# A change to a kernel

A Trainium2 kernel in raw Bass. Each change is traced through the code before it is run; then its result is given, and at the end why.

## The inputs

From the reference program:

~~~python
kernel_name = 'mk_prb_d1_jaxref_r4_4f3c0f'
~~~

The reference program's inputs, by name, type and shape:

~~~text
L0_attn_x: float32 [8, 1024, 256]
L0_attn_Wq: float32 [256, 256]
L0_attn_Wk: float32 [256, 256]
L0_attn_Wv: float32 [256, 256]
L0_attn_Eq: float32 [129, 16]
L0_attn_Ek: float32 [129, 16]
L0_attn_Ev: float32 [129, 16]
L0_ffn_w_router: float32 [256, 8]
L0_ffn_wi: float32 [8, 256, 1024]
L0_ffn_wo: float32 [8, 1024, 256]
~~~

## The kernel

This version passes the check below. Parts that the changes do not touch are left out, as marked.

~~~python
from contextlib import ExitStack
import concourse.bass as bass
import concourse.mybir as mybir
import numpy as np
F32, BF16 = mybir.dt.float32, mybir.dt.bfloat16
ALU, ACT, AX = mybir.AluOpType, mybir.ActivationFunctionType, mybir.AxisListType
P = 128
B, S, D = 8, 1024, 256
H, HD = 16, 16
NT = S // P
DH = D // P
E, CAP, F = 8, 128, 1024
FT = F // P
MAXD = 64
NH = B * H
GH = 4
NG = NH // GH
SLOTS = 6
# ... lines 19 to 24 stand in the diff
EPS = 1e-5
Q_SLOTS = (0, 0, 0, 1, 1, 2)
K_SLOTS = (2, 0, 1, 0, 1, 0)
Q128, Q0, K128, K0 = range(4)
def ge(eng, s, value):
    if not (isinstance(value, int) and value <= 0):
        eng.wait_ge(s, value)
def turns(eng, n, body):
    body(0)
    with eng.Fori(1, n) as k:
        body(k)
def dram(nc, name, shape, dt, kind="Internal"):
    return nc.dram_tensor(name, shape, dt, kind=kind).ap()
class Scratch:
    def __init__(self, nc):
        self.opnd = dram(nc, "opnd", (4, SLOTS, B, D, S), BF16)
        self.vals = dram(nc, "vals", (NH, P, NT, 2, VW), F32)
        self.pos = dram(nc, "pos", (B, P, NT * E), F32)
# ... lines 43 to 49 stand in the diff
        self.skew = dram(nc, "skew", (4, P, NT, 2 * P), F32)
        self.prow = dram(nc, "prow", (8, P, WIN), F32)
def tables_phase(nc, sem, i, scr):
    with ExitStack() as ctx:
        sb = lambda n, s, d=F32: ctx.enter_context(nc.sbuf_tensor(n, s, d))
        NX, NU = P + 1, 3 * P
        ekx, eqx = sb("t_ekx", [KR, NX]), sb("t_eqx", [KR, NX])
        equ = sb("t_equ", [KR, NU])
        cols = sb("t_cols", [KR, 4])
        evx, ev128, ev0 = sb("t_evx", [P, HD]), sb("t_ev128", [P, HD]), sb("t_ev0", [P, HD])
# ... lines 60 to 71 left out
        tv = sb("t_tv", [P, 2, VW])
        zero = sb("t_zero", [P, NT * 2 * P])
        pc = ctx.enter_context(nc.psum_tensor("t_pc", [P, 512], F32))
        loaded, zeroed, prod_ready, const_ready = sem("t_loaded"), sem("t_zeroed"), sem("t_prod"), sem("t_const")
        tables_ready, stored = sem("t_ready"), sem("t_stored")
        with nc.Block() as block:
            @block.sync
            def _(sp):
                for dst, src in ((ekx, i["ekx"]), (eqx, i["eqx"]), (equ, i["equ"]), (cols, i["eqk_cols"][0:KR]),
                                 (evx, i["evx"]), (ev128, i["ev_rows"][:, 0, 0:HD]), (ev0, i["ev_rows"][:, 1, 0:HD]),
# ... lines 82 to 84 left out
                for n in range(4):
                    sp.dma_start(scr.skew[n].rearrange("p t n -> p (t n)"), zero[:]).then_inc(stored, 16)
                sp.wait_ge(tables_ready, 1)
                sp.dma_start(scr.tabq[0:KR, :], outq[:]).then_inc(stored, 16)
                sp.dma_start(scr.tabq[KR:QR, :].rearrange("(a r) n -> a r n", a=1), cpart[:]).then_inc(stored, 16)
                sp.dma_start(scr.tabk.rearrange("c k n -> k c n"), outk[:].rearrange("k (c n) -> k c n", c=2)).then_inc(stored, 16)
                sp.dma_start(scr.tabv.rearrange("c p n -> p c n"), tv[:]).then_inc(stored, 16)
                sp.wait_ge(stored, 16 * 8)
            @block.tensor
            def _(pe):
                pe.wait_ge(prod_ready, 1)
                nc.tensor.matmul(pc[0:1, 0:NX], ones[0:HD, :], prod[0:HD, :], start=True, stop=True).then_inc(const_ready, 1)
            @block.vector
            def _(dve):
# ... lines 99 to 103 left out
                dve.drain()
# ... lines 105 to 111 left out
                dve.drain()
# ... lines 113 to 116 left out
                dve.drain()
                v.tensor_tensor(prod[:, 0:P], prod[:, 0:P], tq[:, 0:P], ALU.mult)
                v.tensor_tensor(prod[:, P:NX], negd[:], diff[:, 1:2], ALU.mult).then_inc(prod_ready, 1)
                def split(src, n, marks3, out):
                    dve.drain()
                    v.tensor_copy(hi[:, 0:n], src)
                    dve.drain()
                    v.tensor_tensor(rest[:, 0:n], src, hi[:, 0:n], ALU.subtract)
                    dve.drain()
                    v.tensor_copy(mid[:, 0:n], rest[:, 0:n])
                    dve.drain()
                    v.tensor_tensor(lo[:, 0:n], rest[:, 0:n], mid[:, 0:n], ALU.subtract)
                    v.tensor_scalar(mix[:, 0:n], hi[:, 0:n], marks3[:, 0:1], None, ALU.mult)
                    dve.drain()
                    v.scalar_tensor_tensor(rest[:, 0:n], mid[:, 0:n], marks3[:, 1:2], mix[:, 0:n], ALU.mult, ALU.add)
                    dve.drain()
# ... lines 133 to 137 left out
                dve.drain()
                v.tensor_copy(cpart[:, 0, :], crow[:])
                dve.drain()
                v.tensor_tensor(crest[:], crow[:], cpart[:, 0, :], ALU.subtract)
                dve.drain()
                v.tensor_copy(cpart[:, 1, :], crest[:])
                dve.drain()
                v.tensor_tensor(cpart[:, 2, :], crest[:], cpart[:, 1, :], ALU.subtract)
                dve.drain()
                dve.sem_inc(tables_ready, 1)
def tokens_phase(nc, sem, i, scr):
    with ExitStack() as ctx:
        sb = lambda n, s, d=F32: ctx.enter_context(nc.sbuf_tensor(n, s, d))
        xt, xn = sb("a_x", [P, NT, D]), sb("a_xn", [P, NT, D])
# ... lines 152 to 154 left out
        ident = sb("a_ident", [P, P])
# ... lines 156 to 166 left out
        lmax, lsub, lexp, prob = (sb(f"a_{n}", [P, NT, E]) for n in ("lmax", "lsub", "lexp", "prob"))
# ... lines 168 to 182 left out
        lg_done, lsub_ready, exp_ready = (sem(f"a_{n}") for n in ("lg", "lsubr", "expr"))
# ... lines 184 to 191 left out
        with nc.Block() as block:
            @block.sync
            def _(sp):
# ... lines 195 to 203 left out
                def body(b):
# ... lines 205 to 209 left out
                    sp.dma_start(scr.pos[b], pos[:]).then_inc(pos_out, 16)
                    sp.dma_start(scr.prob[b], prob[:].rearrange("p t e -> p (t e)")).then_inc(pos_out, 16)
# ... lines 212 to 214 left out
                    for u, (_, op, h) in enumerate(units):
                        ge(sp, lo_ready, NUN * b + u + 1)
                        sp.sem_inc(carrier, 1)
                        for c in range(2):
                            dst = scr.opnd[op + c].rearrange("s b e n -> b e s n")[b, h * P:(h + 1) * P]
                            slots = Q_SLOTS if op == Q128 else K_SLOTS
                            for part, src in enumerate((hi, mid, lo)):
                                at = [s for s in range(SLOTS) if slots[s] == part]
                                step = at[1] - at[0] if len(at) > 1 else 1
                                sp.dma_start(dst[:, at[0]:at[-1] + 1:step, :],
                                             src[:, c:c + 1, :].to_broadcast([P, len(at), S])).then_inc(parts_out, 16)
# ... lines 226 to 230 left out
                sp.wait_ge(pos_out, 32 * B)
                sp.wait_ge(vals_out, 16 * B)
                sp.wait_ge(parts_out, 96 * NUN * B)
                sp.wait_ge(ein_out, 32 * B)
            @block.tensor
            def _(pe):
# ... lines 237 to 239 left out
                def body(b):
                    ge(pe, xn_ready, b + 1)
                    ge(pe, in_evac, 4 * b)
                    for h in range(DH):
                        for half in range(2):
                            for n in range(4):
                                last = t.transpose(big[2 * h + half][:, n * P:(n + 1) * P],
                                                   xn[:, 4 * half + n, h * P:(h + 1) * P], ident[:])
                            last.then_inc(t_done, 1)
                    ge(pe, t_evac, 4 * (b + 1))
                    ge(pe, pos_ready, b)
                    for n in range(NT):
                        for h in range(DH):
                            last = t.matmul(prt[:, n * E:(n + 1) * E], xnT[:, h, n * P:(n + 1) * P], wr[:, h, :],
                                            start=h == 0, stop=h == DH - 1)
                    last.then_inc(lg_done, 1)
                    for n in range(NT):
# ... lines 257 to 260 left out
                        for h in range(DH):
                            last = t.matmul(pproj[n % 2][:, 0:D], xnT[:, h, n * P:(n + 1) * P], wv[:, h, :],
                                            start=h == 0, stop=h == DH - 1)
                        last.then_inc(v_done, 1)
                    for u, (w, _, eh) in enumerate(units):
# ... lines 266 to 269 left out
                        for half in range(2):
                            for h in range(DH):
                                last = t.matmul(pproj[half][:], w[:, h, eh * P:(eh + 1) * P],
                                                xnT[:, h, half * 512:(half + 1) * 512], start=h == 0, stop=h == DH - 1)
                        last.then_inc(pr_done, 1)
                        if u == 0:
# ... lines 276 to 278 left out
                            for k in range(2 * NT - 1):
                                n = 2 * NT - 1 - k
                                last = t.matmul(prt[:, (k + 1) * E:2 * NT * E], tri[:, P:2 * P],
                                                pickb[:, k:k + 1, :].to_broadcast([P, n, E]),
                                                start=False, stop=k == 2 * NT - 2)
                            last.then_inc(rank_done, 1)
                    for n in range(NT):
                        ge(pe, disp_ready, NT * b + n + 1)
                        for h in range(DH):
                            for half in range(2):
                                last = t.matmul(big[2 * h + half][:], xn[:, n, h * P:(h + 1) * P],
                                                disp[:, n % 2, half * 512:(half + 1) * 512],
                                                start=n == 0, stop=n == NT - 1)
                        last.then_inc(disp_used, 1)
                turns(pe, B, body)
            @block.scalar
            def _(act):
                a = nc.scalar
                def body(b):
                    ge(act, var_ready, b + 1)
                    a.activation(std[:], std[:], ACT.Sqrt).then_inc(std_ready, 1)
                    for k in range(4):
                        ge(act, t_done, 4 * b + k + 1)
                        a.copy(xnT[:, k // 2, (k % 2) * 512:(k % 2 + 1) * 512], big[k][:]).then_inc(t_evac, 1)
                    ge(act, lsub_ready, b + 1)
                    a.activation(lexp[:], lsub[:], ACT.Exp).then_inc(exp_ready, 1)
                    for u in range(NUN):
                        ge(act, proj_ready, NUN * b + u + 1)
                        ge(act, parts_out, 96 * (NUN * b + u))
                        a.copy(hi[:], proj[:]).then_inc(hi_ready, 1)
                        ge(act, rest_ready, NUN * b + u + 1)
                        a.copy(mid[:], rest[:]).then_inc(mid_ready, 1)
                    ge(act, ein_out, 32 * b)
                    ge(act, disp_used, NT * (b + 1))
                    for k in range(4):
                        a.copy(ein[:, k // 2, (k % 2) * 512:(k % 2 + 1) * 512], big[k][:]).then_inc(in_evac, 1)
# ... lines 315 to 325 left out
            def _(dve):
# ... lines 327 to 330 left out
                row = lambda ap: ap[:].rearrange("p (t a) -> p t a", a=1).to_broadcast([P, NT, E])
                ie = iota_e[:].rearrange("p (t e) -> p t e", e=E)
                def body(b):
# ... lines 334 to 336 left out
                    dve.drain()
                    for n in range(NT):
                        v.bn_aggr(mv[:, n, :], stats[:, n, :])
                    dve.drain()
                    v.tensor_scalar(std[:], mv[:, :, 1], EPS, None, ALU.add).then_inc(var_ready, 1)
                    ge(dve, std_ready, b + 1)
                    v.reciprocal(rstd[:], std[:])
                    dve.drain()
# ... lines 345 to 350 left out
                    lg = prt[:, 0:NT * E].rearrange("p (t e) -> p t e", e=E)
                    v.tensor_reduce(red[:], lg, AX.X, ALU.max)
                    dve.drain()
                    v.tensor_tensor(lsub[:], lg, row(red), ALU.subtract).then_inc(lsub_ready, 1)
                    ge(dve, exp_ready, b + 1)
                    v.tensor_reduce(rsum[:], lexp[:], AX.X, ALU.add)
                    dve.drain()
                    v.reciprocal(rsum[:], rsum[:])
                    dve.drain()
                    ge(dve, pos_out, 32 * b)
                    v.tensor_tensor(prob[:], lexp[:], row(rsum), ALU.mult)
                    dve.drain()
                    for k in range(2):
                        src = prob if k == 0 else left
                        v.tensor_reduce(red[:], src[:], AX.X, ALU.max)
                        dve.drain()
                        v.tensor_tensor(same[:], src[:], row(red), ALU.is_equal)
                        dve.drain()
                        v.scalar_tensor_tensor(cand[:], same[:], -float(E), ie, ALU.mult, ALU.add)
                        dve.drain()
                        v.tensor_reduce(red[:], cand[:], AX.X, ALU.min)
                        dve.drain()
                        v.tensor_scalar(red[:], red[:], float(E), None, ALU.add)
                        dve.drain()
                        v.tensor_tensor(pick[:, k], ie, row(red), ALU.is_equal)
                        dve.drain()
                        if k == 0:
                            v.scalar_tensor_tensor(left[:], pick[:, 0], -4.0, prob[:], ALU.mult, ALU.add)
                            dve.drain()
# ... lines 380 to 388 left out
                    for u, (_, op, _) in enumerate(units):
# ... lines 390 to 399 left out
                        if u == 1:
# ... lines 401 to 403 left out
                            dve.drain()
                            v.scalar_tensor_tensor(pos[:], prk[:, 0, :], -1.0, prk[:, 1, :], ALU.add, ALU.add).then_inc(pos_ready, 1)
                    dve.drain()
# ... lines 407 to 414 left out
def experts_phase(nc, sem, i, scr):
    GC = B * CAP
    with ExitStack() as ctx:
        sb = lambda n, s, d=F32: ctx.enter_context(nc.sbuf_tensor(n, s, d))
# ... lines 419 to 423 left out
        ph = [ctx.enter_context(nc.psum_tensor(f"e_ph{n}", [P, 512], F32)) for n in range(4)]
        po = [ctx.enter_context(nc.psum_tensor(f"e_po{n}", [P, 512], F32)) for n in range(4)]
        e_in = [sem("e_in0"), sem("e_in1")]
        h_done, h_ready, o_done, o_ready, res_out = (sem(f"e_{n}") for n in ("hd", "hr", "od", "or", "ro"))
        UH, UO = 2 * FT, B
        with nc.Block() as block:
            @block.sync
            def _(sp):
                def load(e, s):
                    for h in range(DH):
                        sp.dma_start(wi[s][:, h, :], i["wi"][e, h * P:(h + 1) * P, :]).then_inc(e_in[s], 16)
                        sp.dma_start(xin[s][:, h, :], scr.ein[e, h].rearrange("p b c -> p (b c)")).then_inc(e_in[s], 16)
# ... lines 436 to 440 left out
                def store(e):
                    ge(sp, o_ready, UO * (e + 1))
                    sp.dma_start(scr.eout.rearrange("b c e d -> e c b d")[e], res[:]).then_inc(res_out, 16)
# ... lines 444 to 452 left out
            def _(pe):
                t = nc.tensor
                def body(pair):
                    for s in range(2):
                        e = 2 * pair + s
                        ge(pe, e_in[s], 96 * (pair + 1))
                        for f in range(FT):
                            for half in range(2):
                                k = 2 * f + half
                                if k >= 4:
                                    ge(pe, h_ready, UH * e + k - 3)
                                for h in range(DH):
                                    last = t.matmul(ph[k % 4][:], wi[s][:, h, f * P:(f + 1) * P],
                                                    xin[s][:, h, half * 512:(half + 1) * 512],
                                                    start=h == 0, stop=h == DH - 1)
                                last.then_inc(h_done, 1)
                        ge(pe, h_ready, UH * (e + 1))
                        for g in range(B):
                            ge(pe, o_ready, UO * e + max(0, g - 3))
                            for f in range(FT):
                                last = t.matmul(po[g % 4][:, 0:D], hid[:, f, g * CAP:(g + 1) * CAP], wo[s][:, f, :],
                                                start=f == 0, stop=f == FT - 1)
                            last.then_inc(o_done, 1)
# ... lines 476 to 483 left out
                                             ACT.Gelu_apprx_tanh).then_inc(h_ready, 1)
                turns(act, E, body)
            @block.vector
            def _(dve):
                def body(e):
                    ge(dve, res_out, 16 * e)
                    for g in range(B):
# ... lines 491 to 499 stand in the diff
RQ_W = 16
NCH = WIN // RQ_W
def attend_phase(nc, sem, i, scr):
    with ExitStack() as ctx:
        sb = lambda n, s, d=F32: ctx.enter_context(nc.sbuf_tensor(n, s, d))
        k128 = sb("d_k128", [KR, 2, GH, S + 2 * PAD], BF16)
        q128 = sb("d_q128", [QR, 2, GH, S], BF16)
        k0, q0 = sb("d_k0", [KR, 2, S], BF16), sb("d_q0", [KR, 2, S], BF16)
        vals = sb("d_vals", [P, 2, NT, 2, VW])
# ... lines 509 to 526 stand in the diff
        group_in = sem("d_group_in")
        head_in = [sem(f"d_head_in{n}") for n in range(2)]
        val_in = [sem(f"d_val_in{n}") for n in range(2)]
        ql_done, ql_ready = sem("d_ql_done"), sem("d_ql_ready")
        skew_out = [sem(f"d_skew_out{n}") for n in range(GH)]
        skew_in = sem("d_skew_in")
        rq_done, band_ready = sem("d_rq_done"), sem("d_band_ready")
        lg_done, lg_added, max_ready, prob_ready = (sem(f"d_{n}") for n in ("lgd", "lga", "maxr", "probr"))
        tp_done, tp_read, near_done, near_read = (sem(f"d_{n}") for n in ("tpd", "tpr", "neard", "nearr"))
        win_out = [sem(f"d_win_out{n}") for n in range(NR)]
        near_in = [sem(f"d_near_in{n}") for n in range(NR)]
        far_ready, pv_done, out_ready = (sem(f"d_{n}") for n in ("farr", "pvd", "outr"))
        out_stored = [sem(f"d_out_stored{n}") for n in range(2)]
        const_loads = [(ident[:], i["ident"]), (qmask[:], i["qmask"]), (fmask[:], i["fmask"]), (tabq[:], scr.tabq),
                       (tabk[:], scr.tabk.rearrange("c k n -> k c n")), (tabv[:], scr.tabv.rearrange("c p n -> p c n"))]
        def window(t):
            a, z = max(0, t * P - PAD), min(S, t * P + P + PAD)
            return a, z, a - (t * P - PAD)
        def opnd_rows(op, g, j):
            return bass.AP(scr.opnd.tensor, op * SLOTS * B * D * S + (GH * g + j) * (HD * S),
                           [[B * D * S, SLOTS], [S, HD], [1, S]])
        def over_groups(eng, main, prefetch):
            for n in range(ST):
# ... lines 550 to 563 stand in the diff
        with nc.Block() as block:
            @block.sync
            def _(sp):
                def load_group(g, par):
                    for j in range(GH):
                        sp.dma_start(q128[0:KR, par, j, :], opnd_rows(Q128, g, j)).then_inc(group_in, 16)
                        sp.dma_start(k128[:, par, j, PAD:PAD + S], opnd_rows(K128, g, j)).then_inc(group_in, 16)
# ... lines 571 to 573 left out
                def load_vals(g, j):
                    sp.dma_start(vals[:, j % 2].rearrange("p t c n -> p (t c n)"),
                                 scr.vals.rearrange("g p t c n -> g p (t c n)")[GH * g + j]).then_inc(val_in[j % 2], 16)
                def prefetch(g, n, par):
                    if n == 0:
                        ge(sp, lg_done, ST * (g - 1))
                        load_group(g, par)
                    for j in range(GH):
                        at = -(-NT * (j + 1) // QL_PER_STEP) + 1
                        if n == at:
                            sp.wait_ge(ql_ready, QL_STEPS * g + at - 1)
                            sp.dma_start(scr.skew[j][:, :, 0:P], qlin[:, j % 2]).then_inc(skew_out[j], 16)
                        if n == at + 1:
                            ge(sp, lg_added, ST * (g - 1))
                            sp.wait_ge(skew_out[j], 16 * (g + 1))
                            for k in range(4):
                                src = bass.AP(scr.skew.tensor, (j * P + 32 * k) * NT * 2 * P,
# ... lines 591 to 603 stand in the diff
                            sp.wait_ge(near_in[n % NR], 16 * (ST // NR * g + n // NR - 1))
                            sp.sem_inc(carrier, 1)
                        sp.wait_ge(prob_ready, ST * g + n + 1)
                        sp.dma_start(scr.prow[n % NT], prob[:, n % NR, (n % NT) * P:(n % NT) * P + WIN]
                                     ).then_inc(win_out[n % NR], 16)
                    k = lag(g, n, 1)
                    if k is not None:
                        ge(sp, near_done, ST * g + k - NR + 1)
                        sp.sem_inc(carrier, 1)
                        sp.wait_ge(win_out[k % NR], 16 * (ST // NR * g + k // NR + 1))
# ... lines 614 to 624 stand in the diff
                load_vals(0, 0)
# ... lines 626 to 632 stand in the diff
                def prefetch(g, n, par):
                    tiles = range(QL_PER_STEP * n, min(ST, QL_PER_STEP * (n + 1)))
                    k = n - RQ_FROM
                    if tiles or 0 <= k < NCH:
                        ge(pe, ql_ready, QL_STEPS * g + min(n, QL_STEPS))
                        ge(pe, band_ready, NCH * g + max(0, k))
                    if n == 0:
                        pe.wait_ge(group_in, 2 * GH * 16 * (g + 1))
                    for q in tiles:
                        last = t.matmul(ql[:, q % QL_PER_STEP, :], q128[:, par, q // NT, (q % NT) * P:(q % NT + 1) * P], tabq[:],
                                        start=True, stop=True)
                    if tiles:
                        last.then_inc(ql_done, 1)
                    if 0 <= k < NCH:
                        for a in range(RQ_W):
                            w = RQ_W * k + a
                            keys = k128[:, par].rearrange("k h (t c) -> k h t c", c=P)[:, :, w // P:w // P + NT, w % P]
# ... lines 650 to 656 stand in the diff
                            pe.wait_ge(head_in[j % 2], 32 * (2 * g + j // 2 + 1))
                        ge(pe, prob_ready, ST * g + n - 1)
                        split = row * P + PAD
                        for a, z in ((0, min(split, 512)), (512, split), (split, 512), (max(split, 512), S)):
                            if z > a:
                                base0 = a >= split
                                q = q0[:, j % 2, :] if base0 else q128[0:KR, par, j, :]
                                keys = k0[:, j % 2, a:z] if base0 else k128[:, par, j, PAD + a:PAD + z]
                                last = t.matmul(lg[n % 2][:, a:z], q[:, row * P:(row + 1) * P], keys, start=True, stop=True)
                        last.then_inc(lg_done, 1)
                    k = lag(g, n, LT)
                    if k is not None:
                        pe.wait_ge(prob_ready, ST * g + k + 1)
                        for half in range(2):
                            ge(pe, tp_read, 2 * (ST * g + k) + half - 1)
                            if half == 0:
                                ge(pe, near_read, ST * g + k - 2)
                            for a in range(4):
                                c0 = PAD + (4 * half + a) * P
                                last = t.transpose(tp[half][:, a * P:(a + 1) * P], prob[:, k % NR, c0:c0 + P], ident[:])
# ... lines 677 to 694 stand in the diff
                        pe.wait_ge(tp_read, 2 * (ST * g + min(n - LT, ST - 1)) + 1)
                        t.transpose(tp[0][:, 0:P], near[:, k % NR, :], ident[:]).then_inc(near_done, 1)
                pe.wait_ge(consts, 16 * len(const_loads))
                pe.wait_ge(cleared, 1)
                over_groups(pe, main, prefetch)
# ... lines 700 to 712 stand in the diff
                        ge(act, win_out[n % NR], 16 * (ST // NR * g + n // NR))
                        act.wait_ge(max_ready, ST * g + n + 1)
                        a.activation(prob[:, n % NR, PAD:PAD + S], lg[n % 2][:], ACT.Exp,
# ... lines 716 to 734 stand in the diff
                        else:
                            ge(pool, far_ready, ST * g + k)
                            p.tensor_tensor(farm[:], probT[:, slot, row - 1:row + 1, :], fmask[:], ALU.mult)
                            pool.drain()
                            p.tensor_tensor(far[:, slot, :], farm[:, 0, :], farm[:, 1, :], ALU.add).then_inc(far_ready, 1)
                pool.wait_ge(consts, 16 * len(const_loads))
                over_groups(pool, main, lambda g, n, par: None)
            @block.vector
            def _(dve):
                v = nc.vector
                def prefetch(g, n, par):
# ... lines 746 to 748 left out
                    for q in tiles:
                        j, row = q // NT, q % NT
                        if row == 0:
                            ge(dve, skew_out[(j - 2) % GH], 16 * (g + 1) if j >= 2 else 16 * g)
                        ins = v.scalar_tensor_tensor(qlin[:, j % 2, row, :], qmask[:], ql[:, q % QL_PER_STEP, P:P + 1],
                                                     ql[:, q % QL_PER_STEP, 0:P], ALU.mult, ALU.add)
                    if tiles:
                        ins.then_inc(ql_ready, 1)
                    k = n - RQ_FROM
                    if 0 <= k < NCH:
                        if k == 0:
                            dve.wait_ge(skew_in, 16 * 4 * GH * (g + 1))
# ... lines 761 to 767 stand in the diff
                        a, z, at = window(n % NT)
                        dve.wait_ge(lg_done, ST * g + n + 1)
                        v.tensor_tensor(lg[n % 2][:, a:z], lg[n % 2][:, a:z],
# ... lines 771 to 790 stand in the diff
                over_groups(dve, main, prefetch)
# ... lines 792 to 805 stand in the diff
        stored = sem("c_stored")
        with nc.Block() as block:
            @block.sync
            def _(sp):
                def load(b, s):
                    for dst, src in ((eo, scr.eout.rearrange("b c e d -> b c (e d)")), (pos, scr.pos), (prob, scr.prob)):
                        sp.dma_start(dst[:, s], src[b]).then_inc(b_in[s], 16)
# ... lines 813 to 820 stand in the diff
                load(1, 1)
                def store(b, s):
                    sp.wait_ge(res_ready, NT * (b + 1))
                    sp.dma_start(y.rearrange("b (t p) d -> b p t d", p=P)[b], res[:, s]).then_inc(stored, 16)
                def body(pair):
                    for s in range(2):
                        store(2 * pair + s, s)
                        load(2 * pair + s + 2, s)
                turns(sp, B // 2 - 1, body)
                store(B - 2, 0)
                store(B - 1, 1)
                sp.wait_ge(stored, 16 * B)
            @block.tensor
            def _(pe):
                t = nc.tensor
                pe.wait_ge(consts, 32)
                def body(pair):
# ... lines 838 to 843 stand in the diff
                                bank = tp[2 * (n % 2) + half]
                                if n >= 2:
                                    ge(pe, tp_read, 2 * (NT * b + n - 2) + half + 1)
                                for a in range(4):
                                    last = t.transpose(bank[:, a * P:(a + 1) * P], comb[:, n % 2, 4 * half + a, :], ident[:])
                                last.then_inc(tp_done, 1)
                            ge(pe, tp_read, 2 * (NT * b + n + 1))
                            ge(pe, res_ready, NT * b + max(0, n - 1))
                            for e in range(E):
                                last = t.matmul(po[n % 2][:, 0:D], combT[:, n % 2, e, :], eo[:, s, e * D:(e + 1) * D],
                                                start=e == 0, stop=e == E - 1)
                            last.then_inc(o_done, 1)
                turns(pe, B // 2, body)
            @block.scalar
            def _(act):
                def body(b):
                    for n in range(NT):
                        for half in range(2):
                            ge(act, tp_done, 2 * (NT * b + n) + half + 1)
                            if half == 0:
                                ge(act, o_done, NT * b + max(0, n - 1))
                            nc.scalar.copy(combT[:, n % 2, 4 * half:4 * half + 4, :].rearrange("p a c -> p (a c)"),
                                           tp[2 * (n % 2) + half][:]).then_inc(tp_read, 1)
                turns(act, B, body)
            @block.vector
            def _(dve):
                v = nc.vector
                dve.wait_ge(consts, 32)
                def body(pair):
                    for s in range(2):
# ... lines 874 to 882 stand in the diff
                            for e in range(E):
                                k = n * E + e
                                ins = v.tensor_scalar(comb[:, n % 2, e, :], iota_c[:], pos[:, s, k:k + 1],
                                                      prob[:, s, k:k + 1], ALU.is_equal, ALU.mult)
                            ins.then_inc(comb_ready, 1)
                        spread(0)
                        for n in range(NT):
# ... lines 890 to 892 left out
                            v.tensor_tensor(res[:, s, n, :], po[n % 2][:, 0:D], base[:, s, n, :], ALU.add).then_inc(res_ready, 1)
                turns(dve, B // 2, body)
def build(nc, ins, y, upto=5):
    with ExitStack() as ctx:
        sem = lambda name: ctx.enter_context(nc.semaphore(name))
        scr = Scratch(nc)
        tables_phase(nc, sem, ins, scr)
        tokens_phase(nc, sem, ins, scr)
        if upto > 2:
            experts_phase(nc, sem, ins, scr)
        if upto > 3:
            attend_phase(nc, sem, ins, scr)
        if upto > 4:
            combine_phase(nc, sem, ins, scr, y)
def layouts(x, Wq, Wk, Wv, Eq, Ek, Ev, wr, wi, wo):
# ... lines 908 to 912 left out
    head_rows = lambda a: np.tile(a, H)
# ... lines 914 to 949 left out
~~~

## The check

Each version is built for the chip and then run in the instruction-level simulator with its race detector on. The run must end, and the outputs must be finite and agree with the reference within bounds. A version can fail by a data race, a semaphore race, a deadlock, NaN or inf, wrong values, a read of memory that it has not written, or a refusal by the build. The simulator fills memory that was never written with NaN and refuses most reads of bytes that still belong to an earlier tile.

## Change 1, to the kernel above

~~~diff
--- before.py
+++ after.py
@@ -19,6 +19,9 @@
 KR = SLOTS * HD
 QR = KR + 3
 VW = HD + 1
+QD = 4
+CG = P // QD
+NQH = NT // QD
 WIN = 2 * P
 PAD = 64
 SCALE = 1.0 / HD ** 0.5
@@ -43,7 +46,7 @@
         self.prob = dram(nc, "prob", (B, P, NT * E), F32)
         self.ein = dram(nc, "ein", (E, DH, P, B, CAP), F32)
         self.eout = dram(nc, "eout", (B, CAP, E, D), F32)
-        self.attn = dram(nc, "attn", (NH, P, NT * HD), F32)
+        self.attn = dram(nc, "attn", (NH, NQH, P, P), F32)
         self.tabq = dram(nc, "tabq", (QR, P + 1), BF16)
         self.tabk = dram(nc, "tabk", (2, KR, 3 * P), BF16)
         self.tabv = dram(nc, "tabv", (2, P, VW), F32)
@@ -491,9 +494,13 @@
                         ge(dve, o_done, UO * e + g + 1)
                         nc.vector.tensor_copy(res[:, g, :], po[g % 4][:, 0:D]).then_inc(o_ready, 1)
                 turns(dve, E, body)
-LT, LU, LP = 2, 4, 5
+LT, LU, LP = 2, 4, 6
 NR = 4
+NP = 2 * QD
 ST = GH * NT
+NQ = ST // QD
+END = ST + LP + 1
+QUAD_STEPS = ((0, 1, 2), (3, 4, "far"), (5, 6), (7, "near"))
 QL_PER_STEP = 3
 QL_STEPS = -(-ST // QL_PER_STEP)
 RQ_FROM = 14
@@ -509,18 +516,17 @@
         band = sb("d_band", [P, 2, GH, NT, WIN])
         qlin = sb("d_qlin", [P, 2, NT, P])
         prob = sb("d_prob", [P, NR, S + 2 * PAD])
-        probT = sb("d_probT", [P, NR, NT, P])
-        farm, far = sb("d_farm", [P, 2, P]), sb("d_far", [P, NR, P])
-        near, nearT = sb("d_near", [P, NR, P]), sb("d_nearT", [P, 2, P])
+        probT = sb("d_probT", [P, NP, NT, P])
+        farm, far = sb("d_farm", [P, 2, P]), sb("d_far", [P, NP, P])
+        near, nearT = sb("d_near", [P, NR, P]), sb("d_nearT", [P, NP, P])
         nmax = sb("d_nmax", [P, NR])
-        rz, out = sb("d_rz", [P, 2, NT]), sb("d_out", [P, 2, NT, HD])
+        out = sb("d_out", [P, 2, P])
         ident, qmask, fmask = sb("d_ident", [P, P]), sb("d_qmask", [P, P]), sb("d_fmask", [P, 2, P])
         tabq, tabk, tabv = sb("d_tabq", [QR, P + 1], BF16), sb("d_tabk", [KR, 2, 3 * P], BF16), sb("d_tabv", [P, 2, VW])
         lg = [ctx.enter_context(nc.psum_tensor(f"d_lg{n}", [P, S], F32)) for n in range(2)]
         tp = [ctx.enter_context(nc.psum_tensor(f"d_tp{n}", [P, 512], F32)) for n in range(2)]
         po = ctx.enter_context(nc.psum_tensor("d_po", [P, 512], F32))
         pk = ctx.enter_context(nc.psum_tensor("d_pk", [P, 512], F32))
-        o = po[:, 0:NT * VW].rearrange("p (t v) -> p t v", t=NT)
         ql = pk[:, 0:QL_PER_STEP * (P + 1)].rearrange("p (k x) -> p k x", k=QL_PER_STEP)
         consts, cleared = sem("d_consts"), sem("d_cleared")
         carrier = sem("d_carrier")
@@ -550,14 +556,14 @@
                 prefetch(0, n, 0)
             def steps(g, par):
                 for n in range(ST):
-                    main(g, n, par, ST)
+                    main(g, n, par)
                     prefetch(g + 1, n, 1 - par)
             steps(0, 0)
             with eng.Fori(0, (NG - 2) // 2) as pair:
                 steps(2 * pair + 1, 1)
                 steps(2 * pair + 2, 0)
-            for n in range(ST + LP + 2):
-                main(NG - 1, n, 1, ST + LP + 2)
+            for n in range(END):
+                main(NG - 1, n, 1)
         def lag(g, n, by):
             k = n - by
             return None if k >= ST or (isinstance(g, int) and g == 0 and k < 0) else k
@@ -591,13 +597,14 @@
                                               [[NT * 2 * P - 1, 32], [2 * P, NT], [1, P + 32]])
                                 sp.dma_start(band[32 * k:32 * k + 32, par, j, :, 32 * k:32 * k + P + 32],
                                              src).then_inc(skew_in, 16)
-                def main(g, n, par, end):
+                def main(g, n, par):
                     j = n // NT
-                    if n < ST and n % NT == 0 and not (end > ST and j == GH - 1):
+                    more = n < ST and not (isinstance(g, int) and g == NG - 1 and j == GH - 1)
+                    if more and n % NT == 0:
                         ge(sp, lg_done, ST * g + n)
                         load_head(g + (j + 1) // GH, (j + 1) % GH)
-                    if n < ST and n % NT == LP and not (end > ST and j == GH - 1):
-                        ge(sp, pv_done, ST * g + NT * j)
+                    if more and n % NT == LP:
+                        ge(sp, pv_done, NQ * g + NQH * j)
                         load_vals(g + (j + 1) // GH, (j + 1) % GH)
                     if n < ST:
                         if not (isinstance(g, int) and g == 0 and n < NT):
@@ -614,11 +621,12 @@
                         src = bass.AP(scr.prow.tensor, (k % NT) * P * WIN, [[WIN + 1, P], [1, P]])
                         sp.dma_start(near[:, k % NR, :], src).then_inc(near_in[k % NR], 16)
                     k = lag(g, n, LP + 1)
-                    if k is not None and k % NT == NT - 1:
-                        sp.wait_ge(out_ready, GH * g + k // NT + 1)
+                    if k is not None and k % QD == QD - 1:
+                        q = k // QD
+                        sp.wait_ge(out_ready, NQ * g + q + 1)
                         sp.sem_inc(carrier, 1)
-                        sp.dma_start(scr.attn[GH * g + k // NT], out[:, (k // NT) % 2].rearrange("p t d -> p (t d)")
-                                     ).then_inc(out_stored[(k // NT) % 2], 16)
+                        sp.dma_start(scr.attn.rearrange("h q p l -> (h q) p l")[NQ * g + q], out[:, q % 2]
+                                     ).then_inc(out_stored[q % 2], 16)
                 for dst, src in const_loads:
                     sp.dma_start(dst, src).then_inc(consts, 16)
                 load_head(0, 0)
@@ -626,7 +634,7 @@
                 sp.wait_ge(cleared, 1)
                 over_groups(sp, main, prefetch)
                 for k in range(2):
-                    sp.wait_ge(out_stored[k], 16 * NH // 2)
+                    sp.wait_ge(out_stored[k], 16 * NG * NQ // 2)
             @block.tensor
             def _(pe):
                 t = nc.tensor
@@ -650,7 +658,7 @@
                             last = t.matmul(pk[:, a * GH * NT:(a + 1) * GH * NT], tabk[:, w // P, WIN - w:WIN - w + P], keys,
                                             start=True, stop=True)
                         last.then_inc(rq_done, 1)
-                def main(g, n, par, end):
+                def main(g, n, par):
                     if n < ST:
                         j, row = n // NT, n % NT
                         if row == 0:
@@ -677,18 +685,31 @@
                             last.then_inc(tp_done, 1)
                     k = lag(g, n, LP)
                     if k is not None:
-                        row, hd = k % NT, k // NT
-                        if row == 0:
-                            ge(pe, out_ready, GH * g + hd)
-                            pe.wait_ge(val_in[hd % 2], 16 * (2 * g + hd // 2 + 1))
-                        pe.wait_ge(tp_read, 2 * (ST * g + k + 1))
-                        for a in range(NT):
-                            t.matmul(o[:, row, :], probT[:, k % NR, a, :], vals[:, hd % 2, a, 0 if a <= row - 2 else 1, :],
-                                     start=a == 0, stop=False)
-                        pe.wait_ge(far_ready, ST * g + k + 1)
-                        t.matmul(o[:, row, :], far[:, k % NR, :], tabv[:, 1, :], start=False, stop=False)
-                        pe.wait_ge(near_read, ST * g + k + 1)
-                        t.matmul(o[:, row, :], nearT[:, k % 2, :], tabv[:, 0, :], start=False, stop=True).then_inc(pv_done, 1)
+                        q, at = k // QD, k % QD
+                        hd = q // NQH
+                        if at == 0:
+                            ge(pe, out_ready, NQ * g + q)
+                            if q % NQH == 0:
+                                pe.wait_ge(val_in[hd % 2], 16 * (2 * g + hd // 2 + 1))
+                            pe.wait_ge(tp_read, 2 * (ST * g + QD * (q + 1)))
+                        for what in QUAD_STEPS[at]:
+                            if what == "far":
+                                pe.wait_ge(far_ready, ST * g + QD * (q + 1))
+                            if what == "near":
+                                pe.wait_ge(near_read, ST * g + QD * (q + 1))
+                            for c in range(QD):
+                                tile = QD * q + c
+                                if what == "far":
+                                    table, probs = tabv[:, 1, :], far[:, tile % NP, :]
+                                elif what == "near":
+                                    table, probs = tabv[:, 0, :], nearT[:, tile % NP, :]
+                                else:
+                                    base = 0 if what <= tile % NT - 2 else 1
+                                    table, probs = vals[:, hd % 2, what, base, :], probT[:, tile % NP, what, :]
+                                last = t.matmul(po[CG * c:CG * c + VW, 0:P], table, probs,
+                                                start=what == 0, stop=what == "near")
+                        if at == QD - 1:
+                            last.then_inc(pv_done, 1)
                     k = lag(g, n, LU)
                     if k is not None:
                         pe.wait_ge(near_in[k % NR], 16 * (ST // NR * g + k // NR + 1))
@@ -700,13 +721,13 @@
             @block.scalar
             def _(act):
                 a = nc.scalar
-                def main(g, n, par, end):
+                def main(g, n, par):
                     k = lag(g, n, LT)
                     if k is not None:
-                        ge(act, pv_done, ST * g + k - NR + 1)
+                        ge(act, pv_done, NQ * g + k // QD - 1)
                         for half in range(2):
                             act.wait_ge(tp_done, 2 * (ST * g + k) + half + 1)
-                            a.copy(probT[:, k % NR, 4 * half:4 * half + 4, :].rearrange("p a c -> p (a c)"),
+                            a.copy(probT[:, k % NP, 4 * half:4 * half + 4, :].rearrange("p a c -> p (a c)"),
                                    tp[half][:]).then_inc(tp_read, 1)
                     if n < ST:
                         ge(act, tp_done, 2 * (ST * g + n - NR + 1))
@@ -716,19 +737,24 @@
                                      bias=nmax[:, n % NR:n % NR + 1]).then_inc(prob_ready, 1)
                     k = lag(g, n, LU)
                     if k is not None:
-                        ge(act, pv_done, ST * g + k - 1)
                         act.wait_ge(near_done, ST * g + k + 1)
-                        a.copy(nearT[:, k % 2, :], tp[0][:, 0:P]).then_inc(near_read, 1)
+                        a.copy(nearT[:, k % NP, :], tp[0][:, 0:P]).then_inc(near_read, 1)
+                    k = lag(g, n, LP)
+                    if k is not None and k % QD == QD - 1:
+                        q = k // QD
+                        ge(act, out_stored[q % 2], 16 * (NQ // 2 * g + q // 2))
+                        act.wait_ge(pv_done, NQ * g + q + 1)
+                        a.copy(out[:, q % 2], po[:, 0:P]).then_inc(out_ready, 1)
                 act.wait_ge(cleared, 1)
                 over_groups(act, main, lambda g, n, par: None)
             @block.gpsimd
             def _(pool):
                 p = nc.gpsimd
-                def main(g, n, par, end):
+                def main(g, n, par):
                     k = lag(g, n, LT)
                     if k is not None:
-                        row, slot = k % NT, k % NR
-                        ge(pool, pv_done, ST * g + k - NR + 1)
+                        row, slot = k % NT, k % NP
+                        ge(pool, pv_done, NQ * g + k // QD - 1)
                         pool.wait_ge(tp_read, 2 * (ST * g + k + 1))
                         if row == 0:
                             p.tensor_tensor(far[:, slot, :], probT[:, slot, 0, :], fmask[:, 1, :], ALU.mult).then_inc(far_ready, 1)
@@ -761,7 +787,7 @@
                         dve.wait_ge(rq_done, NCH * g + k + 1)
                         dst = band[:, par].rearrange("p h t w -> p (h t) w")[:, :, RQ_W * k:RQ_W * (k + 1)]
                         v.tensor_tensor(dst, pk[:].rearrange("p (w n) -> p n w", w=RQ_W), dst, ALU.add).then_inc(band_ready, 1)
-                def main(g, n, par, end):
+                def main(g, n, par):
                     if n < ST:
                         if n == 0:
                             dve.wait_ge(band_ready, NCH * (g + 1))
@@ -771,20 +797,11 @@
                                         band[:, par, n // NT, n % NT, at:at + z - a], ALU.add).then_inc(lg_added, 1)
                         dve.wait_ge(lg_added, ST * g + n + 1)
                         v.tensor_reduce(nmax[:, n % NR:n % NR + 1], lg[n % 2][:], AX.X, ALU.max, negate=True).then_inc(max_ready, 1)
-                    k = lag(g, n, LP)
-                    if k is not None and k % NT == NT - 1:
-                        hd = k // NT
-                        dve.wait_ge(pv_done, ST * g + k + 1)
-                        ge(dve, out_stored[hd % 2], 16 * (2 * g + hd // 2))
-                        v.reciprocal(rz[:, hd % 2, :], o[:, :, HD])
-                        dve.drain()
-                        v.tensor_tensor(out[:, hd % 2], o[:, :, 0:HD],
-                                        rz[:, hd % 2].rearrange("p (t a) -> p t a", a=1).to_broadcast([P, NT, HD]),
-                                        ALU.mult).then_inc(out_ready, 1)
                 v.memset(k128[:], 0.0)
                 v.memset(q128[:], 1.0)
                 v.memset(prob[:], 0.0)
                 v.memset(band[:], 0.0)
+                v.memset(po[:], 0.0)
                 dve.drain()
                 dve.sem_inc(cleared, 1)
                 dve.wait_ge(consts, 16 * len(const_loads))
@@ -792,14 +809,19 @@
 def combine_phase(nc, sem, i, scr, y):
     with ExitStack() as ctx:
         sb = lambda n, s, d=F32: ctx.enter_context(nc.sbuf_tensor(n, s, d))
-        eo, xt, at = (sb(f"c_{n}", [P, 2, NT * D]) for n in ("eo", "x", "at"))
+        eo, xt = (sb(f"c_{n}", [P, 2, NT * D]) for n in ("eo", "x"))
+        at = sb("c_at", [P, 2, H, NQH, P])
+        rz = sb("c_rz", [P, 2, QD, QD])
         pos, prob = sb("c_pos", [P, 2, NT * E]), sb("c_prob", [P, 2, NT * E])
         iota_c, ident = sb("c_iota_c", [P, CAP]), sb("c_ident", [P, P])
         comb, combT = sb("c_comb", [P, 2, E, CAP]), sb("c_combT", [P, 2, E, P])
         base, res = sb("c_base", [P, 2, NT, D]), sb("c_res", [P, 2, NT, D])
         tp = [ctx.enter_context(nc.psum_tensor(f"c_tp{n}", [P, 512], F32)) for n in range(4)]
         po = [ctx.enter_context(nc.psum_tensor(f"c_po{n}", [P, 512], F32)) for n in range(2)]
+        pa = [ctx.enter_context(nc.psum_tensor(f"c_pa{n}", [P, 512], F32)) for n in range(2)]
         consts = sem("c_consts")
+        NA = H // QD * NQH
+        at_done, at_read = sem("c_atd"), sem("c_atr")
         b_in = [sem("c_in0"), sem("c_in1")]
         base_ready, comb_ready, tp_done, tp_read, o_done, res_ready = (
             sem(f"c_{n}") for n in ("baser", "combr", "tpd", "tpr", "od", "resr"))
@@ -813,8 +835,8 @@
                     for k in range(2):
                         sp.dma_start(xt[:, s, k * NT * D // 2:(k + 1) * NT * D // 2].rearrange("p (t d) -> p t d", d=D),
                                      i["x"].rearrange("b (k t p) d -> b k p t d", k=2, p=P)[b, k]).then_inc(b_in[s], 16)
-                        sp.dma_start(at[:, s, k * NT * D // 2:(k + 1) * NT * D // 2].rearrange("p (h n) -> p h n", h=H // 2),
-                                     scr.attn.rearrange("(b k h) p n -> b k p h n", b=B, k=2)[b, k]).then_inc(b_in[s], 16)
+                        sp.dma_start(at[:, s, k * H // 2:(k + 1) * H // 2].rearrange("p h q l -> p (h q) l"),
+                                     scr.attn.rearrange("(b k h) q p l -> b k p (h q) l", b=B, k=2)[b, k]).then_inc(b_in[s], 16)
                 sp.dma_start(iota_c[:], i["iota_c"]).then_inc(consts, 16)
                 sp.dma_start(ident[:], i["ident"]).then_inc(consts, 16)
                 load(0, 0)
@@ -838,6 +860,11 @@
                     for s in range(2):
                         b = 2 * pair + s
                         ge(pe, b_in[s], 112 * (pair + 1))
+                        for u in range(NA):
+                            ge(pe, at_read, NA * b + u - 1 if u >= 2 else NA * b)
+                            for h in range(QD):
+                                last = t.transpose(pa[u % 2][:, h * P:(h + 1) * P], at[:, s, QD * (u // NQH) + h, u % NQH, :], ident[:])
+                            last.then_inc(at_done, 1)
                         for n in range(NT):
                             ge(pe, comb_ready, NT * b + n + 1)
                             for half in range(2):
@@ -874,9 +901,18 @@
                         b = 2 * pair + s
                         ge(dve, b_in[s], 112 * (pair + 1))
                         ge(dve, stored, 16 * b)
-                        v.tensor_tensor(base[:, s].rearrange("p t (h d) -> p t h d", h=H),
-                                        xt[:, s].rearrange("p (t h d) -> p t h d", t=NT, h=H),
-                                        at[:, s].rearrange("p (h t d) -> p t h d", h=H, t=NT), ALU.add)
+                        for u in range(NA):
+                            ge(dve, at_done, NA * b + u + 1)
+                            sums = pa[u % 2][:].rearrange("p (h t c) -> p h t c", h=QD, t=QD)
+                            v.reciprocal(rz[:, u % 2], sums[:, :, :, HD])
+                            dve.drain()
+                            hc, qd = u // NQH, u % NQH
+                            v.tensor_tensor(base[:, s, QD * qd:QD * (qd + 1), QD * HD * hc:QD * HD * (hc + 1)].rearrange("p t (h d) -> p h t d", h=QD),
+                                            sums[:, :, :, 0:HD],
+                                            rz[:, u % 2].rearrange("p h (t a) -> p h t a", a=1).to_broadcast([P, QD, QD, HD]),
+                                            ALU.mult).then_inc(at_read, 1)
+                        dve.drain()
+                        v.tensor_tensor(base[:, s].rearrange("p t d -> p (t d)"), base[:, s].rearrange("p t d -> p (t d)"), xt[:, s], ALU.add)
                         dve.drain()
                         def spread(n):
                             ge(dve, tp_done, 2 * (NT * b + max(0, n - 1)))
~~~

### Trace

1. The diff, in order.
 - Constants: QD=4, CG=32, NQH=2. `attn` becomes (NH, 2, 128, 128).
 - Attend constants: LP=6, NP=8, ST=32, NQ=8, END=39, and `QUAD_STEPS`.
 - Attend buffers: `probT`, `far`, `nearT` get 8 slots; `out` is [P,2,P]; `rz` and `o` go.
 - `main` loses `end` on five engines.
 - SP: `more`, `load_vals` on `pv_done` per quad, stores per quad, final wait.
 - PE: PV matmuls transposed, four tiles in four quadrants of `po`.
 - ACT: new waits; copies `po` to `out`. Pool: slots and wait. DVE: normalisation removed, `po` memset added.
 - Combine: `at` reshaped, `rz`, two `pa` banks, `at_done`/`at_read`; transposes on PE, normalisation on DVE.

2. Space. Attend per partition: k128 18432, q128 16384, k0+q0 8192, vals 2176, band 65536, qlin 8192, prob 18432, probT 32768, farm 1024, far 4096, near 2048, nearT 4096, out 1024, and about 4 KB of constants. The total is about 186 KB in bytes, against about 212,800. Combine is about 114 KiB. Its PSUM is 4+2+2 = 8 banks, exactly full.

3. Are the new matmuls legal? `t.matmul(po[CG * c:CG * c + VW, 0:P], table, probs, ...)` has lhsT [128,17], rhs [128,128] and output [17,128] at partitions 0, 32, 64, 96. The Trainium skill's TensorE page gives 0/32/64/96 as the column tile positions. The operands are fp32 and the output is 512 bytes of one bank. The product is table^T times probT, i.e. (values, queries), the transpose of the old result.

4. Do four open groups in one bank clear one another? The order is what=0 for c=0..3 (all start), then what=1 for c=0..3, and so on. The PSUM page states that `first_mm` clears the bank over the written 32-partition quadrants, and that groups in different quadrants are independent. Each M=17 output lies in one quadrant, so c=1's start leaves c=0's bits set.

5. Rows 17-31 of each quadrant are read by `a.copy(out[:, q % 2], po[:, 0:P])`. Who writes them? `v.memset(po[:], 0.0)` comes before `dve.drain()` and `sem_inc(cleared, 1)`; PE and ACT both wait for `cleared`. No matmul touches their data, so they hold zero.

6. Quad schedule, q=0, g=0. At n=6 PE waits `tp_read` 8; ACT copies tile 3 at n=5. At n=7 the far term waits `far_ready` 4; Pool does tile 3 at n=5. At n=9 the near term waits `near_read` 4; PE's near transpose of tile 3 and ACT's copy are at n=7. `pv_done` becomes 1 at n=9, ACT copies `po` at n=9, and PE at n=10 waits `out_ready` 1 before the next start. SP stores at n=10. None needs a later step of another engine.

7. Slot reuse in `probT`. Tile 8 goes to slot 0 at ACT n=10. Its wait is `NQ * g + k // QD - 1` = 1, so quad 0 has finished, including the far wait that covers Pool's reads. PE reached that at n=9. Pool's `far` uses the same wait.

8. ACT lost `ge(act, pv_done, ST * g + k - 1)` before writing `nearT`. Can slot k%8 still be read? Tile k needs `pv_done` ≥ 8g + k//4 - 1. In the same step the LT branch waited with tile k+2, whose value is at least as large. In the tail, n=34 and 35 have no LT branch, but n=33 waited with tile 31 for 8g+6, and tiles 30 and 31 need 8g+6. Covered.

9. Group boundary, g≥1. n=0 gives k=-6, q=-2, at=2, hd=-1; tiles -8..-5 fall in slots 0..3, the same as tiles 24..27. `val_in[1]` for hd=-1 was awaited at k=24 of the previous group. n=2 gives q=-1: `out_ready` 8g-1, i.e. everything through quad 6 of the old group. `out_stored[1]` for q=-1 is 16(4g-1), which counts all earlier stores in slot 1. Counts agree.

10. `load_vals` at n%8==6 waits `NQ * g + NQH * j`. For j=1 that is 2: head 0 finished at PE n=13, and SP is at n=14. Slot 0 is then free for head 2, needed at n=22. For j=0 and g≥1, 8g is reached at PE n=5, before SP n=6.

11. Tail: n runs to 38. ACT's last copy is k=31 at n=37; SP's last store is k=31 at n=38, inside END. The final wait is 16·32·8/2 = 2048 per slot: 128 stores each. Each slot's next store follows the former one through ACT's `out_stored` wait, so partial DMA increments cannot mix.

12. DVE's removed block held waits on `pv_done` and `out_stored`. Did anything else lean on them? `nmax[n%4]` is protected by `lg_done` n+1, which PE issues after `prob_ready` n-1. `po` and `out` no longer belong to DVE. No loss there.

13. Layout. `NQ * g + q` = 2(4g+hd) + quad, matching `(h q)`. In combine, "(b k h) q p l -> b k p (h q) l" merges strides 2·P·P and P·P, which combine regularly. Loads per batch are 3+4=7, so 112 still holds.

14. Combine PE: NA=8; u≥2 waits `at_read` NA·b+u-1, which frees the bank used by u-2; u<2 waits all of b-1. The transposed tile has columns 32t+v for head 4·(u//2)+h, quad u%2. `(h t c)` with c=32 reads it so; column 16 is the denominator. `base` gets tiles 4qd+t and columns 64hc+16h+d: the old head-major order.

15. Operands: `reciprocal` reads PSUM into SBUF; the product has one PSUM and one SBUF input, with three free dims 4,4,16. The removed addition also had three. `dve.drain()` stands between reciprocal and product, and again before the in-place addition of `xt`. `rz` slots alternate with a drain between reuses.

16. Could `at` be overwritten early? `load(b+2)` follows `res_ready` NT(b+1); DVE reached that after `at_done` for all u. Could PE and DVE stall? DVE's loop needs only `at_done` of b, and PE's needs only `at_read` of b; both come before `spread(0)`. No cycle.

17. Forecast: no fault found on the printed lines. The riskiest new access is the interleaved accumulation in four quadrants of `po`; `start=what == 0` per quadrant, with the `out_ready` wait, closes it. A builder rule on output partition 96 is the remaining doubt. A pass is expected.

Verdict before the run: it passes the check (chance of passing: 85 in 100).

### Result

The version failed with a data race.

~~~text
PsumBankConflict: PSUM bank conflict (core 0): PE WRITE(d_tp0) and the earlier Activation READ(d_tp0) both use PSUM bank 4, partitions 0-31, and nothing orders them: the earlier instruction is Activation instruction #4622 and engine PE is only synchronized with Activation instructions through #4621.
Prior Instruction I-12138 : ACT TensorCopy wait:S[d_neard]>=1023 out=[dt.float32@d_nearT_set+768:[[1024, 128], [1, 128]]] in=[dt.float32@d_tp0_set:[[512, 128], [1, 128]]]  update:S[d_nearr]++1
Current Instruction I-9988 :  PE Matmult wait:S[d_tpr]>=2047 out=[dt.float32@d_tp0_set:[[512, 128], [1, 128]]] in=[dt.float32@d_ident_set:[[128, 128], [1, 128]], dt.float32@d_near_set+384:[[512, 128], [1, 128]]] start_tensor_calc=True stop_tensor_calc=True is_transpose=True tile_size=(128, 128) tile_position=(0, 0)  update:S[d_neard]++1
~~~

## Trying a fix

The current instruction is PE's transpose into `tp[0]` from `near` slot 3, waiting `d_tpr` 2047: with g=31, tile 31 at n=35. The prior one is ACT's copy of `tp[0]` into `nearT` slot 6, waiting `d_neard` 1023: tile 30. Usually PE waits `near_read` for the preceding tile in the `LT` branch, but that branch ends at n=33, and `tp_read` 2047 counts a `probT` copy that ACT makes at n=33, before its near copy of tile 30 at n=34. With `LP` 5, the old PV for k=30 at n=35 waited `near_read` 1023. With `LP` 6 and quads, n=35 has at=1 and no near wait. At n=34, `out_ready` still covers tile 29. The repair must wait for ACT's read of tile k-1. The wait belongs beside the transpose, where it holds in the tail too and does not depend on the PV schedule.

~~~diff
--- before.py
+++ after.py
@@ -714,4 +714,5 @@
                     if k is not None:
                         pe.wait_ge(near_in[k % NR], 16 * (ST // NR * g + k // NR + 1))
+                        ge(pe, near_read, ST * g + k)
                         pe.wait_ge(tp_read, 2 * (ST * g + min(n - LT, ST - 1)) + 1)
                         t.transpose(tp[0][:, 0:P], near[:, k % NR, :], ident[:]).then_inc(near_done, 1)
~~~

For tile 31 the new wait is `near_read` 1023, exactly the increment on the ACT copy in the message. ACT makes that copy at n=34 from PE's transpose of the same step, so no cycle arises. While the `LT` branch runs, its count ST*g+n-4 is already the same value. No space changes. The remaining risk is the combine phase, which the failure may have hidden; its bank reuse and drains recount correctly. Chance of passing: 88 in 100.

The patched version passed the check.

The run confirms that the added `near_read` wait orders the reported pair and that nothing hidden behind it fails this check; the patched version was not run on a chip. The patch cures the fault. Its count repeats the `LT` branch's wait through n=33, and at n=34 `out_ready` already covers tile 29, so only n=35 gains order. No part of the change is given up, and the printed code shows no other place to mend.

## Why change 1 failed

The rule is the Trainium skill's on PSUM: a TensorE write and a ScalarE read of one bank and quadrant at the same time collide: an error is raised, and the read mostly returns wrong data. Before the change the PV block's per-tile `near_read` wait, placed ahead of the near transpose in the same step, kept the two apart in the tail. A chip would be harmed whenever the two overlap, or when the transpose replaces tile 30's data before ACT has read it; twelve matmuls stand between the two transposes, and how often an overlap occurs was not measured.

The trace in hindsight. No step visited PE's reuse of `tp[0]` after ACT's near copy. Step 12 examined the waits lost with DVE's removed block, and step 8 the one lost from ACT. The removed PE line `pe.wait_ge(near_read, ST * g + k + 1)`, once per tile, was never listed, though in the tail it also released the bank for the next near transpose. Step 6 took `near_read` only as the guard of the near term, once per quad.

Step 8 had even noted that "n=34 and 35 have no LT branch", yet asked only about `nearT` slots. The unchanged line `pe.wait_ge(tp_read, 2 * (ST * g + min(n - LT, ST - 1)) + 1)` was printed; in the last group it gives the same value at n=34 and n=35, so it cannot cover a copy made at n=34.

Step 17's named risk, the four quadrants of `po`, was not the fault; its claim that no fault shows on the printed lines was false. The patched version restores the wait beside the transpose.

To carry over. When a per-tile wait on a consumer becomes per-group, list every later write on that engine that relied on it, and recompute the remaining waits in the drain steps, where a clamp such as `min(n - LT, ST - 1)` stops advancing.
